# A change to a kernel

A Trainium2 kernel in Tile for eight cores. Each change is traced through the code before it is run; then its result is given, and at the end why.

## The inputs

From the reference program:

~~~python
kernel_name = 'mk_perceiver_d1_seqx_r4_c0166e'
~~~

The reference program's inputs, by name, type and shape, before any split over the cores:

~~~text
x: bfloat16 [8, 64, 256]
ctx_768: bfloat16 [8, 1601, 192]
L0_xattn_Wq: bfloat16 [256, 1024]
L0_xattn_Wk: bfloat16 [192, 1024]
L0_xattn_Wv: bfloat16 [192, 1024]
L0_xattn_Wo: bfloat16 [1024, 256]
L0_xattn_bo: bfloat16 [256]
L0_attn_norm_w: bfloat16 [256]
L0_attn_x_proj_w: bfloat16 [144, 256]
L0_attn_dt_proj_w: bfloat16 [256, 16]
L0_attn_dt_proj_b: bfloat16 [256]
L0_attn_A_log: bfloat16 [256, 64]
L0_attn_D: bfloat16 [256]
L0_attn_out_proj_w: bfloat16 [256, 256]
L0_ffn_weight: bfloat16 [256, 256]
L0_ffn_bias: bfloat16 [256]
~~~

## The kernel

This version passes the check below. Lines that stand in the diff are not repeated here, as marked.

~~~python
from concourse import mybir
BF = mybir.dt.bfloat16
F = mybir.dt.float32
I32 = mybir.dt.int32
# ... lines 5 to 13 stand in the diff
def kernel(tc, ins, outs):
    nc = tc.nc
    V, S, G, T = nc.vector, nc.scalar, nc.gpsimd, nc.tensor
# ... lines 17 to 179 stand in the diff
        V.tensor_scalar(sc[:], am[:], 1.0 / 7.5, 1e-30, op0=OP.mult, op1=OP.max)
        rc = tl([p, nb], F, "rc" + tag)
        V.reciprocal(rc[:], sc[:])
        v = tl([p, nb, 32], F, "v" + tag)
        V.tensor_tensor(v[:], src, rc[:].unsqueeze(2).to_broadcast([p, nb, 32]), op=OP.mult)
        m = tl([p, nb, 32], F, "m" + tag)
        V.tensor_scalar(m[:].bitcast(I32), v[:].bitcast(I32), 0x7F800000, None, op0=OP.bitwise_and)
        V.tensor_scalar(m[:], m[:], 1.0, 1.5 * 2.0 ** 20, op0=OP.max, op1=OP.mult)
# ... lines 188 to 389 stand in the diff
        cc.remote_dma_broadcast_einops(every[:], mine[:], remote_sem=recv, repeat="R p f -> S p R f")
        cc.wait_inc(recv, 16, acquire=[every[:]])
    nc.sync.dma_start(out=out[:, :, :].rearrange("b q d -> q b d"), in_=every[:])
    sb_cm.__exit__(None, None, None)
~~~

## The check

Each version is built for the chip and then run in the instruction-level simulator with its race detector on. The run must end, and the outputs must be finite and agree with the reference within bounds. A version can fail by a data race, a semaphore race, a deadlock, NaN or inf, wrong values, a read of memory that it has not written, or a refusal by the build. The simulator fills memory that was never written with NaN and refuses most reads of bytes that still belong to an earlier tile. Tile gives a tile its slot at its first write; tiles of one tag take their slots in the order in which the code first writes them, while other ready work may be reordered; a deadlock over slots is found when the kernel is built.

## Change 1, to the kernel above

~~~diff
--- before.py
+++ after.py
@@ -5,9 +5,11 @@
 ACT = mybir.ActivationFunctionType
 OP = mybir.AluOpType
 AX = mybir.AxisListType
-N_KEY = 1601
 KT = 13
-LAST = N_KEY - 12 * 128
+LAST = 1601 - 12 * 128
+NQ = 32
+PW = 416
+C0 = 16
 def input_shard_spec():
     b = ("core_a", "core_b", "hbm")
     return {"x": (b, None, None), "ctx_768": (b, None, None)}
@@ -17,163 +19,181 @@
     out = outs[0]
     sb_cm = tc.sbuf_pool(name="sb", bufs=1)
     sb = sb_cm.__enter__()
+    ps_cm = tc.psum_pool(name="ps", bufs=1)
+    ps = ps_cm.__enter__()
+    tiles = {}
     def tl(shape, dt, name):
-        return sb.tile(shape, dt, name=name)
+        if name not in tiles:
+            tiles[name] = sb.tile(shape, dt, name=name)
+        return tiles[name]
+    def pt(shape, dt, name, tag="gen", bufs=4):
+        return ps.tile(shape, dt, name=name, tag=tag, bufs=bufs)
     S.preload_act_table_set("natural_log_exp_and_others")
     x_in = tl([64, 256], BF, "x_in")
-    ctx = tl([128, KT, 200], BF, "ctx")
+    ctx = tl([128, 6, PW], BF, "ctx")
+    ctxl = tl([LAST, 200], BF, "ctxl")
     wq = tl([128, 2, 1024], BF, "wq")
-    wkA = tl([128, 1024], BF, "wkA")
-    wkB = tl([64, 1024], BF, "wkB")
-    wvA = tl([128, 1024], BF, "wvA")
-    wvB = tl([128, 1024], BF, "wvB")
+    wk = tl([96, 2, 1024], BF, "wk")
+    wv = tl([96, 2, 1024], BF, "wv")
     wo = tl([128, 8, 256], BF, "wo")
     bo = tl([1, 256], BF, "bo")
     nw = tl([128, 2], BF, "nw")
-    xpw0 = tl([128, 256], BF, "xpw0")
-    xpw1 = tl([16, 256], BF, "xpw1")
+    xpd = tl([16, 256], BF, "xpd")
+    xbc = tl([128, 256], BF, "xbc")
     dtw = tl([128, 2, 16], BF, "dtw")
-    dtb = tl([128, 2], BF, "dtb")
+    dtb = tl([1, 256], BF, "dtb")
     alog = tl([128, 2, 64], BF, "alog")
     dD = tl([128, 2], BF, "dD")
     opw = tl([128, 2, 256], BF, "opw")
     fw = tl([128, 2, 256], BF, "fw")
     fb = tl([1, 256], BF, "fb")
-    nc.sync.dma_start(out=x_in[:], in_=ins["x"][0, :, :])
+    def row(nm):
+        return ins[nm][:].rearrange("(o d) -> o d", o=1)
     cx = ins["ctx_768"]
-    nc.scalar.dma_start(out=wkA[:], in_=ins["L0_xattn_Wk"][0:128, :])
-    nc.scalar.dma_start(out=wkB[:], in_=ins["L0_xattn_Wk"][128:192, :])
-    nc.sync.dma_start(out=wq[:], in_=ins["L0_xattn_Wq"][:, :].rearrange("(k p) f -> p k f", p=128))
-    main = cx[0, 0:1536, :].rearrange("(p t) c -> p t c", p=128)
-    nc.sync.dma_start(out=ctx[:, 0:6, 0:192], in_=main[:, 0:6, :])
-    nc.scalar.dma_start(out=ctx[:, 6:12, 0:192], in_=main[:, 6:12, :])
-    nc.sync.dma_start(out=ctx[0:LAST, 12, 0:192], in_=cx[0, 1536:1601, :])
-    G.dma_start(out=alog[:], in_=ins["L0_attn_A_log"][:, :].rearrange("(k p) n -> p k n", p=128))
-    G.dma_start(out=xpw0[:], in_=ins["L0_attn_x_proj_w"][0:128, :])
-    G.dma_start(out=xpw1[:], in_=ins["L0_attn_x_proj_w"][128:144, :])
-    G.dma_start(out=dtw[:], in_=ins["L0_attn_dt_proj_w"][:, :].rearrange("(k p) r -> p k r", p=128))
-    G.dma_start(out=opw[:], in_=ins["L0_attn_out_proj_w"][:, :].rearrange("(k p) d -> p k d", p=128))
-    G.dma_start(out=fw[:], in_=ins["L0_ffn_weight"][:, :].rearrange("(k p) d -> p k d", p=128))
-    for t, nm in ((nw, "L0_attn_norm_w"), (dtb, "L0_attn_dt_proj_b"), (dD, "L0_attn_D")):
-        with nc.allow_non_contiguous_dma(reason="small vectors"):
-            G.dma_start(out=t[:], in_=ins[nm][:].rearrange("(k p) -> p k", p=128))
-    G.dma_start(out=bo[:], in_=ins["L0_xattn_bo"][:].rearrange("(o d) -> o d", o=1))
-    G.dma_start(out=fb[:], in_=ins["L0_ffn_bias"][:].rearrange("(o d) -> o d", o=1))
-    nc.sync.dma_start(out=wvA[:], in_=ins["L0_xattn_Wv"][0:128, :])
-    nc.sync.dma_start(out=wvB[0:64, :], in_=ins["L0_xattn_Wv"][128:192, :])
-    nc.sync.dma_start(out=wo[:], in_=ins["L0_xattn_Wo"][:, :].rearrange("(k p) d -> p k d", p=128))
+    main = cx[0, 0:1536, :].rearrange("(p t) c -> p (t c)", p=128)
+    D = nc.sync.dma_start
+    D(out=x_in[:], in_=ins["x"][0, :, :])
+    D(out=wk[:], in_=ins["L0_xattn_Wk"][:, :].rearrange("(k p) f -> p k f", p=96))
+    D(out=wq[:], in_=ins["L0_xattn_Wq"][:, :].rearrange("(k p) f -> p k f", p=128))
+    for i in range(2):
+        D(out=ctx[:, 3 * i:3 * i + 3, C0:C0 + 384],
+          in_=main[:, 1152 * i:1152 * i + 1152].rearrange("p (t c) -> p t c", c=384))
+    D(out=ctxl[:, 1:193], in_=cx[0, 1536:1601, :])
+    D(out=xpd[:], in_=ins["L0_attn_x_proj_w"][0:16, :])
+    D(out=xbc[:], in_=ins["L0_attn_x_proj_w"][16:144, :])
+    D(out=dtw[:], in_=ins["L0_attn_dt_proj_w"][:, :].rearrange("(k p) r -> p k r", p=128))
+    D(out=opw[:], in_=ins["L0_attn_out_proj_w"][:, :].rearrange("(k p) d -> p k d", p=128))
+    with nc.allow_non_contiguous_dma(reason="small vectors"):
+        D(out=nw[:], in_=ins["L0_attn_norm_w"][:].rearrange("(k p) -> p k", p=128))
+        D(out=dD[:], in_=ins["L0_attn_D"][:].rearrange("(k p) -> p k", p=128))
+    D(out=wv[:], in_=ins["L0_xattn_Wv"][:, :].rearrange("(k p) f -> p k f", p=96))
+    D(out=wo[:], in_=ins["L0_xattn_Wo"][:, :].rearrange("(k p) d -> p k d", p=128))
+    D(out=bo[:], in_=row("L0_xattn_bo"))
+    D(out=dtb[:], in_=row("L0_attn_dt_proj_b"))
+    D(out=alog[:], in_=ins["L0_attn_A_log"][:, :].rearrange("(k p) n -> p k n", p=128))
+    D(out=fw[:], in_=ins["L0_ffn_weight"][:, :].rearrange("(k p) d -> p k d", p=128))
+    D(out=fb[:], in_=row("L0_ffn_bias"))
+    eps = tl([64, 3], F, "eps")
+    G.memset(eps[:, 0:1], 1e-5)
+    G.memset(eps[:, 1:2], 1e-11)
     idf = tl([128, 128], F, "idf")
     G.memset(idf[:], 0.0)
     G.affine_select(out=idf[:], in_=idf[:], compare_op=OP.not_equal, fill=1.0, base=0,
                     pattern=[[-1, 128]], channel_multiplier=1)
     idb = tl([128, 128], BF, "idb")
     G.tensor_copy(idb[:], idf[:])
+    G.memset(ctx[:, :, C0 - 1:C0], 1.0)
+    G.memset(ctx[:, :, C0 + 384:C0 + 385], 1.0)
+    G.memset(ctxl[:, 0:1], 1.0)
     ones1 = tl([1, 64], BF, "ones1")
     G.memset(ones1[:], 1.0)
-    G.memset(ctx[:, :, 192:193], 1.0)
-    G.memset(wvB[64:128, :], 0.0)
-    ctxTA = tl([128, KT, 128], BF, "ctxTA")
-    ctxTB = tl([128, KT, 128], BF, "ctxTB")
-    G.memset(ctxTB[64:128], 0.0)
-    qtA = tl([128, 1024], BF, "qtA")
-    qtB = tl([128, 1024], BF, "qtB")
-    G.memset(qtB[64:128, :], 0.0)
-    utA = tl([128, 1024], BF, "utA")
-    utB = tl([128, 1024], BF, "utB")
-    G.memset(utB[64:128, :], 0.0)
-    def ln_stats(src, tag):
-        st = tl([64, 6], F, "st" + tag)
-        V.bn_stats(st[:], src)
-        mv = tl([64, 2], F, "mv" + tag)
-        V.bn_aggr(mv[:], st[:])
-        return mv
-    epsln = tl([64, 1], F, "epsln")
-    G.memset(epsln[:], 1e-5)
-    epsrms = tl([64, 1], F, "epsrms")
-    G.memset(epsrms[:], 1e-6)
-    def rsqrt(src, eps, tag):
-        r = tl([64, 1], F, "rs" + tag)
-        S.activation(r[:], src, ACT.Ln, bias=eps[:])
-        S.activation(r[:], r[:], ACT.Exp, scale=-0.5)
-        return r
-    ps1_cm = tc.psum_pool(name="ps1", bufs=1, reuse_waits="tile")
-    ps1 = ps1_cm.__enter__()
-    mv = ln_stats(x_in[:], "1")
-    rstd = rsqrt(mv[:, 1:2], epsln, "1")
+    onec = tl([128, 1], F, "onec")
+    G.memset(onec[:], 1.0)
+    def ctx_rows(kt, n, aug):
+        if kt == 12:
+            return ctxl[0:n, 0:193] if aug else ctxl[0:n, 1:193]
+        o = C0 + 192 * (kt % 2)
+        if not aug:
+            return ctx[0:n, kt // 2, o:o + 192]
+        return ctx[0:n, kt // 2, o - 1:o + 192] if kt % 2 == 0 else ctx[0:n, kt // 2, o:o + 193]
+    def rows_of(kt):
+        return 128 if kt < 12 else LAST
+    st1 = tl([64, 6], F, "st1")
+    V.bn_stats(st1[:], x_in[:])
+    mv1 = tl([64, 2], F, "mv1")
+    V.bn_aggr(mv1[:], st1[:])
+    rs1 = tl([64, 1], F, "rs1")
+    S.activation(rs1[:], mv1[:, 1:2], ACT.Ln, bias=eps[:, 0:1])
+    S.activation(rs1[:], rs1[:], ACT.Exp, scale=-0.5)
     xn1 = tl([64, 256], BF, "xn1")
-    V.tensor_scalar(xn1[:], x_in[:], mv[:, 0:1], rstd[:], op0=OP.subtract, op1=OP.mult)
-    px = ps1.tile([128, 2, 64], BF, name="tr", bufs=2)
+    V.tensor_scalar(xn1[:], x_in[:], mv1[:, 0:1], rs1[:], op0=OP.subtract, op1=OP.mult)
+    px = pt([128, 2, 64], BF, "px")
     for k in range(2):
         T.transpose(px[:, k, :], xn1[:, k * 128:(k + 1) * 128], idb[0:64, 0:64])
     xn1T = tl([128, 2, 64], BF, "xn1T")
     V.tensor_copy(xn1T[:], px[:])
     wkT = tl([128, 8, 192], BF, "wkT")
     for g in range(2):
-        pw = ps1.tile([128, 4, 192], BF, name="tr", bufs=2)
+        pw = pt([128, 4, 192], BF, "pw")
         for i in range(4):
             hp = 4 * g + i
-            T.transpose(pw[:, i, 0:128], wkA[:, hp * 128:(hp + 1) * 128], idb[:])
-            T.transpose(pw[:, i, 128:192], wkB[:, hp * 128:(hp + 1) * 128], idb[0:64, 0:64])
-        S.activation(wkT[:, 4 * g:4 * g + 4, :], pw[:], ACT.Copy)
-    pq = ps1.tile([128, 8, 64], F, name="pq")
+            for k in range(2):
+                T.transpose(pw[:, i, k * 96:(k + 1) * 96], wk[:, k, hp * 128:(hp + 1) * 128], idb[0:96, 0:96])
+        (S.copy if g else V.tensor_copy)(wkT[:, 4 * g:4 * g + 4, :], pw[:])
+    pq = pt([128, 8, 64], F, "pq")
     for hp in range(8):
         for k in range(2):
             T.matmul(pq[:, hp, :], lhsT=wq[:, k, hp * 128:(hp + 1) * 128], rhs=xn1T[:, k, :],
                      start=(hp == 0 and k == 0), stop=(k == 1), skip_group_check=True)
     qT = tl([128, 8, 64], BF, "qT")
-    V.tensor_copy(qT[:], pq[:])
-    pqa = ps1.tile([128, 2, 8, 64], F, name="pqa")
-    pqb = ps1.tile([64, 2, 8, 64], F, name="pqb")
-    for hp in range(8):
+    V.tensor_copy(qT[:, 0:4], pq[:, 0:4])
+    V.tensor_copy(qT[:, 4:8], pq[:, 4:8])
+    qt = [tl([96, 2, 2, 8, NQ], BF, "qt%d" % i) for i in range(2)]
+    for k in range(2):
         for h2 in range(2):
+            pqt = pt([96, 8, 64], F, "pqt")
             r = slice(h2 * 64, h2 * 64 + 64)
-            T.matmul(pqa[:, h2, hp, :], lhsT=wkT[r, hp, 0:128], rhs=qT[r, hp, :],
-                     start=(hp == 0), stop=True, skip_group_check=True)
-    for hp in range(8):
-        for h2 in range(2):
-            r = slice(h2 * 64, h2 * 64 + 64)
-            T.matmul(pqb[:, h2, hp, :], lhsT=wkT[r, hp, 128:192], rhs=qT[r, hp, :],
-                     start=(hp == 0), stop=True, skip_group_check=True)
-    V.tensor_copy(qtA[:], pqa[:].rearrange("p a b q -> p (a b q)"))
-    S.activation(qtB[0:64, :], pqb[:].rearrange("p a b q -> p (a b q)"), ACT.Copy)
-    for g, (k0, k1) in enumerate(((0, 5), (5, 10), (10, 13))):
-        pt = ps1.tile([128, 5, 192], BF, name="tr", bufs=2)
+            for hp in range(8):
+                T.matmul(pqt[:, hp, :], lhsT=wkT[r, hp, k * 96:(k + 1) * 96], rhs=qT[r, hp, :],
+                         start=(hp == 0), stop=True, skip_group_check=True)
+            for i in range(2):
+                (V.tensor_copy if h2 else S.copy)(qt[i][:, k, h2], pqt[:, :, i * NQ:(i + 1) * NQ])
+    ctxT = tl([96, 2, KT * 128], BF, "ctxT")
+    for g, (k0, k1) in enumerate(((0, 4), (4, 8), (8, 12), (12, 13))):
+        pc = pt([96, 2, 4, 128], BF, "pc")
         for kt in range(k0, k1):
-            n = 128 if kt < 12 else LAST
-            T.transpose(pt[:, kt - k0, 0:n], ctx[0:n, kt, 0:128], idb[0:n, 0:n])
-        if k1 == 13:
-            V.tensor_copy(ctxTA[:, k0:12, :], pt[:, 0:2, 0:128])
-            V.tensor_copy(ctxTA[:, 12, 0:LAST], pt[:, 2, 0:LAST])
-        else:
-            V.tensor_copy(ctxTA[:, k0:k1, :], pt[:, 0:k1 - k0, 0:128])
-    for g, (k0, k1) in enumerate(((0, 7), (7, 13))):
-        pt = ps1.tile([64, 7, 128], BF, name="tr", bufs=2)
-        for kt in range(k0, k1):
-            n = 128 if kt < 12 else LAST
-            T.transpose(pt[:, kt - k0, 0:n], ctx[0:n, kt, 128:192], idb[0:n, 0:n])
-        if k1 == 13:
-            S.activation(ctxTB[0:64, k0:12, :], pt[:, 0:5, :], ACT.Copy)
-            S.activation(ctxTB[0:64, 12, 0:LAST], pt[:, 5, 0:LAST], ACT.Copy)
-        else:
-            S.activation(ctxTB[0:64, k0:k1, :], pt[:, 0:k1 - k0, :], ACT.Copy)
-    opwT = tl([128, 2, 256], BF, "opwT")
-    po = ps1.tile([128, 2, 256], BF, name="tr", bufs=2)
-    for k in range(2):
-        for o in range(2):
-            T.transpose(po[:, k, o * 128:(o + 1) * 128], opw[:, o, k * 128:(k + 1) * 128], idb[:])
-    V.tensor_copy(opwT[:], po[:])
-    xpwT = tl([128, 2, 144], BF, "xpwT")
-    pp = ps1.tile([128, 2, 144], BF, name="tr", bufs=2)
-    for k in range(2):
-        T.transpose(pp[:, k, 0:128], xpw0[:, k * 128:(k + 1) * 128], idb[:])
-        T.transpose(pp[:, k, 128:144], xpw1[:, k * 128:(k + 1) * 128], idb[0:16, 0:16])
-    V.tensor_copy(xpwT[:], pp[:])
-    dtwT = tl([16, 2, 128], BF, "dtwT")
-    pd = ps1.tile([16, 2, 128], BF, name="tr", bufs=2)
-    for k in range(2):
-        T.transpose(pd[:, k, :], dtw[:, k, :], idb[:])
-    V.tensor_copy(dtwT[:], pd[:])
-    def quantize(src, p, nb, dst, tag, eng=V):
+            n = rows_of(kt)
+            for k in range(2):
+                T.transpose(pc[:, k, kt - k0, 0:n], ctx_rows(kt, n, False)[:, k * 96:(k + 1) * 96], idb[0:n, 0:n])
+        w = (k1 - k0) * 128 if k1 < 13 else LAST
+        V.tensor_copy(ctxT[:, 0, k0 * 128:k0 * 128 + w], pc[:, 0].rearrange("p a b -> p (a b)")[:, 0:w])
+        S.copy(ctxT[:, 1, k0 * 128:k0 * 128 + w], pc[:, 1].rearrange("p a b -> p (a b)")[:, 0:w])
+    def prep_scan_weights():
+        nwf = tl([128, 2], F, "nwf")
+        G.tensor_copy(nwf[:], nw[:])
+        xbcT = tl([128, 2, 128], BF, "xbcT")
+        pp = pt([128, 2, 128], BF, "pp")
+        for k in range(2):
+            T.transpose(pp[:, k, :], xbc[:, k * 128:(k + 1) * 128], idb[:])
+        for k in range(2):
+            V.tensor_scalar(xbcT[:, k, :], pp[:, k, :], nwf[:, k:k + 1], None, op0=OP.mult)
+        dtwT = tl([16, 256], BF, "dtwT")
+        pd = pt([16, 2, 128], BF, "pd")
+        for k in range(2):
+            T.transpose(pd[:, k, :], dtw[:, k, :], idb[:])
+        V.tensor_copy(dtwT[:], pd[:].rearrange("p k d -> p (k d)"))
+        wdl = tl([128, 2, 256], BF, "wdl")
+        pl = pt([128, 2, 256], F, "pl")
+        for k in range(2):
+            T.matmul(pl[:, k, :], lhsT=xpd[:, k * 128:(k + 1) * 128], rhs=dtwT[:], start=True, stop=True,
+                     skip_group_check=True)
+        for k in range(2):
+            V.tensor_scalar(wdl[:, k, :], pl[:, k, :], nwf[:, k:k + 1], None, op0=OP.mult)
+        opwT = tl([128, 2, 256], BF, "opwT")
+        po = pt([128, 2, 256], BF, "po")
+        for k in range(2):
+            for o in range(2):
+                T.transpose(po[:, k, o * 128:(o + 1) * 128], opw[:, o, k * 128:(k + 1) * 128], idb[:])
+        V.tensor_copy(opwT[:], po[:])
+        expA = tl([128, 2, 64], BF, "expA")
+        S.activation(expA[:], alog[:], ACT.Exp)
+        m32 = tl([128, 32], BF, "m32")
+        m8 = tl([128, 8], BF, "m8")
+        mg = tl([128, 8], F, "mg")
+        with nc.allow_low_precision(reason="zeros and ones"):
+            V.tensor_reduce(m32[:], idf[:].rearrange("p (g j) -> p j g", g=4), axis=AX.X, op=OP.add)
+            V.tensor_reduce(m8[:], idf[:].rearrange("p (g j) -> p j g", g=16), axis=AX.X, op=OP.add)
+        V.tensor_reduce(mg[:], idf[:].rearrange("p (h g j) -> p g h j", h=2, g=8), axis=AX.XY, op=OP.add)
+        mk1 = tl([128, 32, 34], BF, "mk1")
+        mk2 = tl([128, 8, 32], BF, "mk2")
+        G.tensor_copy(mk1[:], m32[:].unsqueeze(2).to_broadcast([128, 32, 34]))
+        G.tensor_copy(mk2[:], m8[:].unsqueeze(2).to_broadcast([128, 8, 32]))
+        for i in range(2):
+            G.memset(tl([128, 4, 128], BF, "lb%d" % i)[:], 0.0)
+            G.memset(tl([128, NQ, 2], BF, "cbd%d" % i)[:], 0.0)
+            G.memset(tl([128, 2, 64], BF, "uT%d" % i)[:], 0.0)
+            G.memset(tl([128, 2, 34], BF, "dtr%d" % i)[:], 1e36)
+    def quantize(src, p, nb, dst, tag):
         am = tl([p, nb], F, "am" + tag)
         V.tensor_reduce(am[:], src, axis=AX.X, op=OP.max, apply_absolute_value=True)
         sc = tl([p, nb], F, "sc" + tag)
@@ -188,202 +208,271 @@
         V.scalar_tensor_tensor(v[:], v[:], -(2.0 ** -20), m[:], op0=OP.add, op1=OP.add)
         V.tensor_tensor(v[:], v[:], m[:], op=OP.subtract)
         V.tensor_tensor(dst, v[:], sc[:].unsqueeze(2).to_broadcast([p, nb, 32]), op=OP.mult)
-    wd = tl([128, 2, 256], BF, "wd")
-    quantize(fw[:].rearrange("p k (b e) -> p (k b) e", e=32), 128, 16,
-             wd[:].rearrange("p k (b e) -> p (k b) e", e=32), "w")
-    wdT = tl([128, 2, 256], BF, "wdT")
-    po = ps1.tile([128, 2, 256], BF, name="tr", bufs=2)
-    for k in range(2):
-        for o in range(2):
-            T.transpose(po[:, k, o * 128:(o + 1) * 128], wd[:, o, k * 128:(k + 1) * 128], idb[:])
-    V.tensor_copy(wdT[:], po[:])
-    ps1_cm.__exit__(None, None, None)
-    m32 = tl([128, 32], BF, "m32")
-    with nc.allow_low_precision(reason="zeros and ones"):
-        V.tensor_reduce(m32[:], idf[:].rearrange("p (g j) -> p j g", g=4), axis=AX.X, op=OP.add)
-    mk1 = tl([128, 32, 64], BF, "mk1")
-    mk2 = tl([128, 32, 128], BF, "mk2")
-    G.tensor_copy(mk1[:], m32[:].unsqueeze(2).to_broadcast([128, 32, 64]))
-    G.tensor_copy(mk2[:], m32[:].unsqueeze(2).to_broadcast([128, 32, 128]))
-    expA = tl([128, 2, 64], BF, "expA")
-    S.activation(expA[:], alog[:], ACT.Exp)
-    lb = tl([128, 2, 128], BF, "lb")
-    G.memset(lb[:], 0.0)
-    cbd = tl([128, 64, 2], BF, "cbd")
-    G.memset(cbd[:], 0.0)
-    dtbf = tl([128, 2], F, "dtbf")
-    G.tensor_copy(dtbf[:], dtb[:])
-    ps2_cm = tc.psum_pool(name="ps2", bufs=1, reuse_waits="tile")
-    ps2 = ps2_cm.__enter__()
-    U = ps2.tile([128, 4, 2, 256], F, name="U")
-    for kt in range(KT):
-        n = 128 if kt < 12 else LAST
-        s = ps2.tile([128, 1024], F, name="s", bufs=2)
+    def prep_ffn_weights():
+        wd = tl([128, 2, 256], BF, "wd")
+        quantize(fw[:].rearrange("p k (b e) -> p (k b) e", e=32), 128, 16,
+                 wd[:].rearrange("p k (b e) -> p (k b) e", e=32), "w")
+        wdT = tl([128, 2, 256], BF, "wdT")
+        po = pt([128, 2, 256], BF, "po")
+        for k in range(2):
+            for o in range(2):
+                T.transpose(po[:, k, o * 128:(o + 1) * 128], wd[:, o, k * 128:(k + 1) * 128], idb[:])
+        V.tensor_copy(wdT[:], po[:])
+    den = tl([128, 8], F, "den")
+    def new_u():
+        return [pt([128, 2, 256], F, "U", tag="u", bufs=2) for _ in range(2)]
+    def ucol(kt):
+        return slice(1, 194) if kt % 2 else slice(0, 193)
+    def attend(i):
+        U = new_u()
+        for kt in range(KT):
+            n = rows_of(kt)
+            s = pt([128, 512], F, "s", tag="s", bufs=2)
+            for k in range(2):
+                T.matmul(s[0:n, :], lhsT=ctxT[:, k, kt * 128:kt * 128 + n],
+                         rhs=qt[i][:, k].rearrange("p a b q -> p (a b q)"), start=(k == 0), stop=(k == 1))
+            p = sb.tile([128, 512], BF, name="p", bufs=4)
+            S.activation(p[0:n, :], s[0:n, :], ACT.Exp, scale=0.125)
+            for j in range(4):
+                T.matmul(U[j // 2][:, j % 2, ucol(kt)], lhsT=p[0:n, j * 128:(j + 1) * 128],
+                         rhs=ctx_rows(kt, n, True), start=(kt == 0 and j % 2 == 0), stop=(kt == KT - 1),
+                         skip_group_check=True)
+        return U
+    def attend_max(i):
+        U = new_u()
+        for j in range(4):
+            qcols = qt[i][:].rearrange("p k a b q -> p k (a b q)")
+            mx = tl([128, 4], F, "rowmax")
+            sp = []
+            for b in range(4):
+                w = min(512, 1601 - 512 * b)
+                s = pt([128, 512], F, "smax")
+                for k in range(2):
+                    T.matmul(s[:, 0:w], lhsT=qcols[:, k, j * 128:(j + 1) * 128],
+                             rhs=ctxT[:, k, 512 * b:512 * b + w], start=(k == 0), stop=(k == 1))
+                V.tensor_reduce(mx[:, b:b + 1], s[:, 0:w], axis=AX.X, op=OP.max)
+                sp.append(s)
+            nm = tl([128, 1], F, "nm")
+            V.tensor_reduce(nm[:], mx[:], axis=AX.X, op=OP.max)
+            V.tensor_scalar(nm[:], nm[:], -0.125, None, op0=OP.mult)
+            pr = tl([128, 1601], BF, "pr")
+            for b in range(4):
+                w = min(512, 1601 - 512 * b)
+                S.activation(pr[:, 512 * b:512 * b + w], sp[b][:, 0:w], ACT.Exp, bias=nm[:], scale=0.125)
+            for kt in range(KT):
+                n = rows_of(kt)
+                pp = pt([128, 128], BF, "pp", tag="s", bufs=2)
+                T.transpose(pp[0:n, :], pr[:, kt * 128:kt * 128 + n], idb[:])
+                p = tl([128, 128], BF, "pT%d" % (kt % 2))
+                V.tensor_copy(p[0:n, :], pp[0:n, :])
+                T.matmul(U[j // 2][:, j % 2, ucol(kt)], lhsT=p[0:n, :], rhs=ctx_rows(kt, n, True),
+                         start=(kt == 0 and j % 2 == 0), stop=(kt == KT - 1), skip_group_check=True)
+        return U
+    x1 = tl([64, 256], F, "x1")
+    yx = tl([128, 2, 64], BF, "yx")
+    def finish_attention(i, U):
+        rows = slice(i * NQ, (i + 1) * NQ)
+        rden = tl([128, 4], F, "rden%d" % i)
+        un = [tl([128, 2, 192], BF, "un%d%d" % (i, b)) for b in range(2)]
+        for b in range(2):
+            dd = den[:, i * 4 + 2 * b:i * 4 + 2 * b + 2]
+            V.tensor_reduce(dd, U[b][:, :, 0:194:193], axis=AX.X, op=OP.add)
+            V.reciprocal(rden[:, 2 * b:2 * b + 2], dd)
+        for jj in range(2):
+            V.tensor_scalar(un[0][:, jj, :], U[0][:, jj, 1:193], rden[:, jj:jj + 1], None, op0=OP.mult)
+            S.activation(un[1][:, jj, :], U[1][:, jj, 1:193], ACT.Copy, scale=rden[:, 2 + jj:3 + jj])
+        uT = tl([96, 2, 16, NQ], BF, "uTa%d" % i)
+        for k in range(2):
+            pu = pt([96, 4, 128], BF, "pu")
+            for j in range(4):
+                T.transpose(pu[:, j, :], un[j // 2][:, j % 2, k * 96:(k + 1) * 96], idb[:])
+            (S.copy if k else V.tensor_copy)(uT[:, k].rearrange("p h q -> p (h q)"),
+                                             pu[:].rearrange("p a b -> p (a b)"))
+        poT = pt([128, 8, NQ], F, "poT")
+        for k in range(2):
+            for hp in range(8):
+                for h2 in range(2):
+                    h = 2 * hp + h2
+                    T.matmul(poT[h2 * 64:h2 * 64 + 64, hp, :], lhsT=wv[:, k, h * 64:(h + 1) * 64],
+                             rhs=uT[:, k, h2 * 8 + hp, :], start=(k == 0 and hp == 0), stop=(k == 1),
+                             skip_group_check=True)
+        oT = tl([128, 8, NQ], BF, "oT%d" % i)
+        V.tensor_copy(oT[:], poT[:])
+        p1 = pt([64, 256], F, "p1")
+        T.matmul(p1[rows], lhsT=ones1[:, 0:NQ], rhs=bo[:], start=True, stop=False)
+        T.matmul(p1[rows], lhsT=idb[0:64, rows], rhs=x_in[:], start=False, stop=False)
+        for hp in range(8):
+            T.matmul(p1[rows], lhsT=oT[:, hp, :], rhs=wo[:, hp, :], start=False, stop=(hp == 7))
+        return p1
+    def scan_front(i, p1):
+        rows = slice(i * NQ, (i + 1) * NQ)
+        n = str(i)
+        st = tl([64, 6], F, "st2")
+        V.bn_stats(st[rows], p1[rows])
+        mv = tl([64, 2], F, "mv2")
+        V.bn_aggr(mv[rows], st[rows])
+        fac = tl([64, 2], F, "fac")
+        S.activation(fac[rows, 1:2], mv[rows, 1:2], ACT.Ln, bias=eps[rows, 1:2], scale=1.0 + 1e-6)
+        S.activation(fac[rows, 0:1], mv[rows, 1:2], ACT.Ln, bias=eps[rows, 0:1])
+        S.activation(fac[rows], fac[rows], ACT.Exp, scale=-0.5)
+        xr = tl([64, 256], BF, "xr")
+        V.tensor_scalar(xr[rows], p1[rows], mv[rows, 0:1], fac[rows, 1:2], op0=OP.subtract, op1=OP.mult)
+        S.copy(x1[rows], p1[rows])
+        ln2 = tl([64, 256], BF, "ln2")
+        G.tensor_scalar(ln2[rows], x1[rows], mv[rows, 0:1], fac[rows, 0:1], op0=OP.subtract, op1=OP.mult)
+        px = pt([128, 2, NQ], BF, "pxr")
+        for k in range(2):
+            T.transpose(px[:, k, :], xr[rows, k * 128:(k + 1) * 128], idb[rows, rows])
+        xrT = tl([128, 2, NQ], BF, "xrT" + n)
+        V.tensor_copy(xrT[:], px[:])
+        wdl, xbcT = tiles["wdl"], tiles["xbcT"]
+        pdt = pt([128, 2, NQ], F, "pdt")
+        for kk in range(2):
+            T.matmul(pdt[:, kk, :], lhsT=dtb[:, kk * 128:(kk + 1) * 128], rhs=ones1[:, 0:NQ],
+                     start=(kk == 0), stop=False, skip_group_check=True)
+            for k in range(2):
+                T.matmul(pdt[:, kk, :], lhsT=wdl[:, k, kk * 128:(kk + 1) * 128], rhs=xrT[:, k, :],
+                         start=False, stop=(k == 1), skip_group_check=True)
+        pbc = pt([128, 128], F, "pbc")
         for h in range(2):
-            c = slice(h * 512, h * 512 + 512)
-            T.matmul(s[0:n, c], lhsT=ctxTA[:, kt, 0:n], rhs=qtA[:, c], start=True, stop=False)
+            for k in range(2):
+                T.matmul(pbc[h * 64:h * 64 + NQ, 0:64], lhsT=xrT[:, k, :], rhs=xbcT[:, k, 0:64],
+                         start=(k == 0), stop=(k == 1), skip_group_check=True)
         for h in range(2):
-            c = slice(h * 512, h * 512 + 512)
-            T.matmul(s[0:n, c], lhsT=ctxTB[:, kt, 0:n], rhs=qtB[:, c], start=False, stop=True)
-        p = sb.tile([128, 1024], BF, name="p", bufs=3)
-        S.activation(p[0:n, :], s[0:n, :], ACT.Exp, scale=0.125)
-        for j in range(8):
-            T.matmul(U[:, j // 2, j % 2, 0:193], lhsT=p[0:n, j * 128:(j + 1) * 128], rhs=ctx[0:n, kt, 0:193],
-                     start=(kt == 0 and j % 2 == 0), stop=(kt == KT - 1), skip_group_check=True)
-    rden = tl([128, 8], F, "rden")
-    V.reciprocal(rden[:].rearrange("p (a b) -> p a b", b=2), U[:, :, :, 192])
-    un = tl([128, 8, 192], BF, "un")
-    for j in range(8):
-        if j % 2 == 0:
-            V.tensor_scalar(un[:, j, :], U[:, j // 2, j % 2, 0:192], rden[:, j:j + 1], None, op0=OP.mult)
-        else:
-            S.activation(un[:, j, :], U[:, j // 2, j % 2, 0:192], ACT.Copy, scale=rden[:, j:j + 1])
-    ps2_cm.__exit__(None, None, None)
-    ps3_cm = tc.psum_pool(name="ps3", bufs=1, reuse_waits="tile")
-    ps3 = ps3_cm.__enter__()
-    pua = ps3.tile([128, 1024], BF, name="pua")
-    pub = ps3.tile([64, 1024], BF, name="pub")
-    for j in range(8):
-        T.transpose(pua[:, j * 128:(j + 1) * 128], un[:, j, 0:128], idb[:])
-        T.transpose(pub[:, j * 128:(j + 1) * 128], un[:, j, 128:192], idb[:])
-    V.tensor_copy(utA[:], pua[:])
-    S.activation(utB[0:64, :], pub[:], ACT.Copy)
-    poT = ps3.tile([128, 8, 64], F, name="poT")
-    for kk, (w, u) in enumerate(((wvA, utA), (wvB, utB))):
-        for hp in range(8):
-            for h2 in range(2):
-                h = 2 * hp + h2
-                T.matmul(poT[h2 * 64:h2 * 64 + 64, hp, :], lhsT=w[:, h * 64:(h + 1) * 64],
-                         rhs=u[:, (h2 * 8 + hp) * 64:(h2 * 8 + hp) * 64 + 64],
-                         start=(kk == 0 and hp == 0), stop=(kk == 1), skip_group_check=True)
-    oT = tl([128, 8, 64], BF, "oT")
-    V.tensor_copy(oT[:], poT[:])
-    p1 = ps3.tile([64, 256], F, name="p1")
-    T.matmul(p1[:], lhsT=ones1[:], rhs=bo[:], start=True, stop=False)
-    T.matmul(p1[:], lhsT=idb[0:64, 0:64], rhs=x_in[:], start=False, stop=False)
-    for hp in range(8):
-        T.matmul(p1[:], lhsT=oT[:, hp, :], rhs=wo[:, hp, :], start=False, stop=(hp == 7))
-    mv2 = ln_stats(p1[:], "2")
-    rstd2 = rsqrt(mv2[:, 1:2], epsln, "2")
-    x1 = tl([64, 256], F, "x1")
-    S.activation(x1[:], p1[:], ACT.Copy)
-    ln2 = tl([64, 256], BF, "ln2")
-    V.tensor_scalar(ln2[:], p1[:], mv2[:, 0:1], rstd2[:], op0=OP.subtract, op1=OP.mult)
-    ms = tl([64, 1], F, "ms")
-    V.tensor_scalar(ms[:], mv2[:, 1:2], rstd2[:], rstd2[:], op0=OP.mult, op1=OP.mult)
-    rr = rsqrt(ms[:], epsrms, "r")
-    xr = tl([64, 256], BF, "xr")
-    V.tensor_scalar(xr[:], ln2[:], rr[:], None, op0=OP.mult)
-    pt2 = ps3.tile([128, 4, 64], BF, name="pt2")
-    for k in range(2):
-        T.transpose(pt2[:, 2 + k, :], xr[:, k * 128:(k + 1) * 128], idb[0:64, 0:64])
-    for k in range(2):
-        T.transpose(pt2[:, k, :], ln2[:, k * 128:(k + 1) * 128], idb[0:64, 0:64])
-    xnT = tl([128, 2, 64], BF, "xnT")
-    V.tensor_tensor(xnT[:], pt2[:, 2:4, :], nw[:].unsqueeze(2).to_broadcast([128, 2, 64]), op=OP.mult)
-    xD = tl([128, 2, 64], F, "xD")
-    V.tensor_tensor(xD[:], pt2[:, 0:2, :], dD[:].unsqueeze(2).to_broadcast([128, 2, 64]), op=OP.mult)
-    ppr = ps3.tile([128, 256], F, name="ppr")
-    for k in range(2):
-        T.matmul(ppr[0:16, 0:64], lhsT=xpwT[:, k, 0:16], rhs=xnT[:, k, :], start=(k == 0), stop=(k == 1))
-    dlo = tl([16, 64], BF, "dlo")
-    V.tensor_copy(dlo[:], ppr[0:16, 0:64])
-    pdt = ps3.tile([128, 2, 64], F, name="pua")
-    for k in range(2):
-        T.matmul(pdt[:, k, :], lhsT=dtwT[:, k, :], rhs=dlo[:], start=True, stop=True)
-    pbc = ps3.tile([128, 2, 64], F, name="pub")
-    for h in range(2):
-        for k in range(2):
-            T.matmul(pbc[h * 64:h * 64 + 64, 0, :], lhsT=xnT[:, k, :], rhs=xpwT[:, k, 16:80],
-                     start=(k == 0), stop=(k == 1))
-    for h in range(2):
-        for k in range(2):
-            T.matmul(pbc[h * 64:h * 64 + 64, 1, :], lhsT=xpwT[:, k, 80:144], rhs=xnT[:, k, :],
-                     start=(k == 0), stop=(k == 1))
-    z = tl([128, 2, 64], F, "z")
-    for k in range(2):
-        V.tensor_scalar(z[:, k, :], pdt[:, k, :], dtbf[:, k:k + 1], None, op0=OP.add)
-    ez = tl([128, 2, 64], F, "ez")
-    V.scalar_tensor_tensor(ez[:], z[:], -1.0, z[:], op0=OP.mult, op1=OP.min)
-    S.activation(ez[:], ez[:], ACT.Exp)
-    S.activation(ez[:], ez[:], ACT.Ln, bias=1.0)
-    dt = tl([128, 2, 64], BF, "dt")
-    V.scalar_tensor_tensor(dt[:], z[:], 0.0, ez[:], op0=OP.max, op1=OP.add)
-    for h in range(2):
-        for g in range(2):
-            r = slice(h * 64 + g * 32, h * 64 + g * 32 + 32)
-            S.activation(lb[r, g, h * 64:h * 64 + 64], pbc[r, 0, :], ACT.Copy)
-    for h in range(2):
-        S.activation(cbd[h * 64:h * 64 + 64, :, h], pbc[h * 64:h * 64 + 64, 1, :], ACT.Copy)
-    uT = tl([128, 2, 64], BF, "uT")
-    V.tensor_tensor(uT[:], dt[:], xnT[:], op=OP.mult)
-    pu = ps3.tile([128, 128], BF, name="pt2")
-    T.transpose(pu[:], uT[:].rearrange("p k t -> p (k t)"), idb[:])
-    u = tl([128, 128], BF, "u")
-    S.activation(u[:], pu[:], ACT.Copy)
-    dtr = tl([128, 2, 64], BF, "dtr")
-    V.tensor_copy(dtr[:], dt[:])
-    V.memset(dtr[:, :, 0:1], 1e36)
-    bd1 = tl([128, 2, 32, 64], BF, "bd1")
-    for k in range(2):
-        V.tensor_tensor(bd1[:, k], mk1[:], dtr[:, k, :].unsqueeze(1).to_broadcast([128, 32, 64]), op=OP.mult)
-    bd2 = tl([128, 32, 128], BF, "bd2")
-    V.tensor_tensor(bd2[:], mk2[:], u[:].unsqueeze(1).to_broadcast([128, 32, 128]), op=OP.mult)
-    ps3_cm.__exit__(None, None, None)
-    ps4_cm = tc.psum_pool(name="ps4", bufs=1, reuse_waits="tile")
-    ps4 = ps4_cm.__enter__()
-    H = tl([128, 128, 64], BF, "H")
-    px2 = ps4.tile([64, 256], F, name="px2")
-    T.matmul(px2[:], lhsT=idf[0:64, 0:64], rhs=x1[:], start=True, stop=False)
-    for ch in range(8):
-        r = slice((ch // 2) * 32, (ch // 2) * 32 + 32)
-        e = sb.tile([128, 16, 64], BF, name="e", bufs=3)
+            for k in range(2):
+                T.matmul(pbc[h * 64:h * 64 + 64, 64:64 + NQ], lhsT=xbcT[:, k, 64:128], rhs=xrT[:, k, :],
+                         start=False, stop=(k == 1), skip_group_check=True)
+        az = tl([128, 2, NQ], F, "az" + n)
+        S.activation(az[:], pdt[:], ACT.Abs)
+        S.activation(az[:], az[:], ACT.Exp, scale=-1.0)
+        S.activation(az[:], az[:], ACT.Ln, bias=1.0)
+        dtr = tiles["dtr" + n]
+        o = 1 - i
+        V.scalar_tensor_tensor(dtr[:, :, 1:NQ + 1 - o], pdt[:, :, o:], 0.0, az[:, :, o:], op0=OP.max, op1=OP.add)
+        dt = tl([128, 2, NQ], BF, "dt" + n)
+        V.scalar_tensor_tensor(dt[:], pdt[:], 0.0, az[:], op0=OP.max, op1=OP.add)
+        xw = tl([128, 2, NQ], BF, "xw" + n)
+        G.tensor_tensor(xw[:], xrT[:], nw[:].unsqueeze(2).to_broadcast([128, 2, NQ]), op=OP.mult)
+        uT = tiles["uT" + n]
+        V.tensor_tensor(uT[:, :, 0:NQ], dt[:], xw[:], op=OP.mult)
+        pu = pt([128, 128], BF, "puu")
+        T.transpose(pu[:], uT[:].rearrange("p k t -> p (k t)"), idb[:])
+        u = tl([128, 128], BF, "u" + n)
+        S.copy(u[:], pu[:])
+        lb, cbd, mg = tiles["lb" + n], tiles["cbd" + n], tiles["mg"]
+        for h in range(2):
+            r = slice(h * 64, h * 64 + NQ)
+            V.tensor_tensor(lb[r, :, h * 64:h * 64 + 64], pbc[r, 0:64].unsqueeze(1).to_broadcast([NQ, 4, 64]),
+                            mg[r, 0:4].unsqueeze(2).to_broadcast([NQ, 4, 64]), op=OP.mult)
+        for h in range(2):
+            r = slice(h * 64, h * 64 + 64)
+            S.copy(cbd[r, :, h], pbc[r, 64:64 + NQ])
+        return ln2
+    def scan(i):
+        n = str(i)
+        seg = NQ + i
+        mk1, mk2, expA = tiles["mk1"], tiles["mk2"], tiles["expA"]
+        dtr, u, lb = tiles["dtr" + n], tiles["u" + n], tiles["lb" + n]
+        H = tl([128, 128, seg], BF, "H" + n)
+        for jb in range(4):
+            j0 = jb * 8
+            bd1 = sb.tile([128, 2, 8, 34], BF, name="bd1", bufs=2)
+            V.tensor_tensor(bd1[:, :, :, 0:seg], mk1[:, j0:j0 + 8, 0:seg].unsqueeze(1).to_broadcast([128, 2, 8, seg]),
+                            dtr[:, :, 0:seg].unsqueeze(2).to_broadcast([128, 2, 8, seg]), op=OP.mult)
+            bd2 = sb.tile([128, 8, 4, 8], BF, name="bd2", bufs=2)
+            uv = u[:].rearrange("p (r j) -> p r j", r=4)[:, :, j0:j0 + 8]
+            V.tensor_tensor(bd2[:], mk2[:].rearrange("p t (r j) -> p t r j", r=4),
+                            uv.unsqueeze(1).to_broadcast([128, 8, 4, 8]), op=OP.mult)
+            for r in range(4):
+                rs = slice(r * 32, r * 32 + 32)
+                d0 = r * 32 + j0
+                pa = pt([128, 8, seg], F, "pa")
+                for k in range(2):
+                    T.matmul(pa[k * 64:k * 64 + 64], lhsT=expA[rs, k, :], rhs=bd1[rs, k, :, 0:seg],
+                             start=True, stop=True, tile_position=(r * 32, k * 64))
+                e = sb.tile([128, 8 * seg], BF, name="e", bufs=4)
+                S.activation(e[:], pa[:].rearrange("p d t -> p (d t)"), ACT.Exp, scale=-1.0)
+                pb = pt([128, 8, seg], F, "pb")
+                if i:
+                    T.matmul(pb[:, :, 0], lhsT=idb[:], rhs=tiles["H0"][:, d0:d0 + 8, NQ - 1],
+                             start=True, stop=True, skip_group_check=True)
+                for g in range(4):
+                    T.matmul(pb[:, :, i + g * 8:i + g * 8 + 8].rearrange("p d t -> p t d"), lhsT=lb[:, g, :],
+                             rhs=bd2[:, :, r, :], start=(g == 0 and not i), stop=True, skip_group_check=True)
+                V.tensor_tensor_scan(H[:, d0:d0 + 8, :].rearrange("p d t -> p (d t)"), e[:],
+                                     pb[:].rearrange("p d t -> p (d t)"), 0.0, op0=OP.mult, op1=OP.add)
+        return H
+    def scan_out(i, H, ln2):
+        rows = slice(i * NQ, (i + 1) * NQ)
+        pl = pt([128, 2, NQ], BF, "pl2")
+        for k in range(2):
+            T.transpose(pl[:, k, :], ln2[rows, k * 128:(k + 1) * 128], idb[rows, rows])
+        xD = tl([128, 2, NQ], F, "xD%d" % i)
+        V.tensor_tensor(xD[:], pl[:], dD[:].unsqueeze(2).to_broadcast([128, 2, NQ]), op=OP.mult)
+        cbd = tiles["cbd%d" % i]
+        yT = pt([128, NQ, 2], F, "yT")
+        for t in range(NQ):
+            T.matmul(yT[:, t, :], lhsT=H[:, :, t + i], rhs=cbd[:, t, :], start=True, stop=True, skip_group_check=True)
+        V.tensor_tensor(yx[:, :, rows], yT[:].rearrange("p t k -> p k t"), xD[:], op=OP.add)
+    mine = tl([64, 256], BF, "mine")
+    def finish():
+        px2 = pt([64, 256], F, "px2")
+        T.matmul(px2[:], lhsT=idf[0:64, 0:64], rhs=x1[:], start=True, stop=False)
+        for k in range(2):
+            T.matmul(px2[:], lhsT=yx[:, k, :], rhs=tiles["opwT"][:, k, :], start=False, stop=(k == 1))
+        st = tl([64, 6], F, "st3")
+        V.bn_stats(st[:], px2[:])
+        mv = tl([64, 2], F, "mv3")
+        V.bn_aggr(mv[:], st[:])
+        rs = tl([64, 1], F, "rs3")
+        S.activation(rs[:], mv[:, 1:2], ACT.Ln, bias=eps[:, 0:1])
+        S.activation(rs[:], rs[:], ACT.Exp, scale=-0.5)
+        x2 = tl([64, 256], F, "x2")
+        S.copy(x2[:], px2[:])
+        ln3 = tl([64, 256], F, "ln3")
+        V.tensor_scalar(ln3[:], px2[:], mv[:, 0:1], rs[:], op0=OP.subtract, op1=OP.mult)
+        xd = tl([64, 256], BF, "xd")
+        quantize(ln3[:].rearrange("p (b e) -> p b e", e=32), 64, 8,
+                 xd[:].rearrange("p (b e) -> p b e", e=32), "x")
+        pxd = pt([128, 2, 64], BF, "pxd")
+        for k in range(2):
+            T.transpose(pxd[:, k, :], xd[:, k * 128:(k + 1) * 128], idb[0:64, 0:64])
+        xdT = tl([128, 2, 64], BF, "xdT")
+        V.tensor_copy(xdT[:], pxd[:])
+        pf = pt([64, 256], F, "pf")
+        T.matmul(pf[:], lhsT=idf[0:64, 0:64], rhs=x2[:], start=True, stop=False)
+        T.matmul(pf[:], lhsT=ones1[:], rhs=fb[:], start=False, stop=False)
+        for k in range(2):
+            T.matmul(pf[:], lhsT=xdT[:, k, :], rhs=tiles["wdT"][:, k, :], start=False, stop=(k == 1))
+        V.tensor_copy(mine[:], pf[:])
+    def after_attention(i, U):
+        return scan_front(i, finish_attention(i, U))
+    U0 = attend(0)
+    prep_scan_weights()
+    l0 = after_attention(0, U0)
+    U1 = attend(1)
+    l1 = after_attention(1, U1)
+    okd = tl([128, 8], F, "okd")
+    V.tensor_scalar(okd[:], den[:], 1e-18, None, op0=OP.is_ge)
+    V.scalar_tensor_tensor(okd[:], den[:], 1e18, okd[:], op0=OP.is_le, op1=OP.mult)
+    okm = tl([128, 1], F, "okm")
+    V.tensor_reduce(okm[:], okd[:], axis=AX.X, op=OP.min)
+    pok = pt([1, 1], F, "pok")
+    T.matmul(pok[:], lhsT=okm[:], rhs=onec[:], start=True, stop=True)
+    oki = tl([1, 1], I32, "oki")
+    V.tensor_copy(oki[:], pok[:])
+    H0 = scan(0)
+    prep_ffn_weights()
+    scan_out(0, H0, l0)
+    scan_out(1, scan(1), l1)
+    finish()
+    good = nc.values_load(oki[0:1, 0:1], min_val=0, max_val=128)
+    with tc.If(good < 128):
         for i in range(2):
-            pa = ps4.tile([128, 8, 64], F, name="pa", bufs=2)
-            for k in range(2):
-                j0 = (ch % 2) * 16 + i * 8
-                T.matmul(pa[k * 64:k * 64 + 64], lhsT=expA[r, k, :], rhs=bd1[r, k, j0:j0 + 8, :],
-                         start=True, stop=True, tile_position=(r.start, k * 64))
-            S.activation(e[:, i * 8:i * 8 + 8, :], pa[:], ACT.Exp, scale=-1.0)
-        pb = ps4.tile([128, 16, 64], F, name="pb", bufs=2)
-        for i in range(2):
-            d0 = ch * 16 + i * 8
-            for g in range(2):
-                T.matmul(pb[:, i * 8:i * 8 + 8, g * 32:g * 32 + 32].rearrange("p d t -> p t d"),
-                         lhsT=lb[:, g, :], rhs=bd2[:, :, d0:d0 + 8], start=(g == 0), stop=(g == 1),
-                         skip_group_check=True)
-        V.tensor_tensor_scan(H[:, ch * 16:ch * 16 + 16, :].rearrange("p d t -> p (d t)"),
-                             e[:].rearrange("p d t -> p (d t)"), pb[:].rearrange("p d t -> p (d t)"),
-                             0.0, op0=OP.mult, op1=OP.add)
-    yT = ps4.tile([128, 64, 2], F, name="yT")
-    for t in range(64):
-        T.matmul(yT[:, t, :], lhsT=H[:, :, t], rhs=cbd[:, t, :], start=True, stop=True, skip_group_check=True)
-    yx = tl([128, 2, 64], BF, "yx")
-    V.tensor_tensor(yx[:], yT[:].rearrange("p t k -> p k t"), xD[:], op=OP.add)
-    for k in range(2):
-        T.matmul(px2[:], lhsT=yx[:, k, :], rhs=opwT[:, k, :], start=False, stop=(k == 1))
-    mv3 = ln_stats(px2[:], "3")
-    rstd3 = rsqrt(mv3[:, 1:2], epsln, "3")
-    x2 = tl([64, 256], F, "x2")
-    S.activation(x2[:], px2[:], ACT.Copy)
-    ln3 = tl([64, 256], F, "ln3")
-    V.tensor_scalar(ln3[:], px2[:], mv3[:, 0:1], rstd3[:], op0=OP.subtract, op1=OP.mult)
-    xd = tl([64, 256], BF, "xd")
-    quantize(ln3[:].rearrange("p (b e) -> p b e", e=32), 64, 8,
-             xd[:].rearrange("p (b e) -> p b e", e=32), "x")
-    pxd = ps4.tile([128, 2, 64], BF, name="yT")
-    for k in range(2):
-        T.transpose(pxd[:, k, :], xd[:, k * 128:(k + 1) * 128], idb[0:64, 0:64])
-    xdT = tl([128, 2, 64], BF, "xdT")
-    V.tensor_copy(xdT[:], pxd[:])
-    pf = ps4.tile([64, 256], F, name="px2")
-    T.matmul(pf[:], lhsT=idf[0:64, 0:64], rhs=x2[:], start=True, stop=False)
-    T.matmul(pf[:], lhsT=ones1[:], rhs=fb[:], start=False, stop=False)
-    for k in range(2):
-        T.matmul(pf[:], lhsT=xdT[:, k, :], rhs=wdT[:, k, :], start=False, stop=(k == 1))
-    mine = tl([64, 256], BF, "mine")
-    V.tensor_copy(mine[:], pf[:])
-    ps4_cm.__exit__(None, None, None)
+            ln2 = after_attention(i, attend_max(i))
+            scan_out(i, scan(i), ln2)
+        finish()
+    ps_cm.__exit__(None, None, None)
     every = tl([64, 8, 256], BF, "every")
     with tc.collective(replica_groups=[list(range(8))], shared_outs=[every[:]], sems=1) as cc:
         (recv,) = cc.sems
~~~

### Trace

1. Hunks in order.
 (a) Constants: `NQ`, `PW`, `C0`.
 (b) `tl` caches by name. One PSUM pool has tags gen (4), u (2) and s (2). Loads are reshaped: ctx [128,6,416], ctxl, wk/wv [96,2,1024].
 (c) Transposes, pq/pqt and ctxT use gen.
 (d) Weight prep and masks mk1, mk2, mg; preset lb, cbd, uT, dtr.
 (e) `attend`, `attend_max`, `finish_attention`, per half i of 32 queries.
 (f) `scan_front` (pdt, pbc), `scan` with a carried state, `scan_out`, `finish`.
 (g) Denominator test, `values_load`, `tc.If`. The collective is unchanged.

2. Does PSUM fit? The tags hold 4+2+2 = 8 slots. The largest tiles are pq [128,8,64] F = 2048 B, pc 2·4·128·2 = 2048 B, U 2·256·4 = 2048 B and s = 2048 B. Each is one bank, so exactly eight banks. SBUF is well under its limit: H0 and H1 are 8192 + 8448 B, ctxT 6656 B, and the rest are a few KiB each.

3. Can the slots deadlock? `attend(1)` needs both u slots. U0's last readers sit in `finish_attention(0, U0)`, earlier in the code. `attend_max` holds four smax tiles in gen and takes pp from tag s, so no fifth gen tile is needed there. In `finish`, px2 is read before pxd and pf need more than two further slots. No cycle appears.

4. Context packing. A slot has a one at column 15, two tokens in 16..399, and a one at 400. Even kt reads [15:208] into U 0:193; odd kt reads [208:401] into 1:194; kt=12 reads ctxl 0:193 into 0:193. Values always land in U 1..192. Denominators land in columns 0 and 193, summed by `U[b][:, :, 0:194:193]`. At kt=0, j=0 the start clears all quadrants (M=128). Column 193 is first met at kt=1 with a clear bit, hence an overwrite. This is sound.

5. ctxT: does the last group run odd? n=65 two-byte elements, so the Trainium skill's PSUM page has the 66th half-word zeroed. That half-word lies inside pc, and only `[:, 0:w]` with w=65 is copied, to columns 1536:1601. Harmless.

6. Query folding. pqt for each (k, h2) is its own tile, so row tiles 0 and 64 never share a bank. qt column order is h2, hp, q, so block j holds four hp of h2=j//2. After transposing, uT index j*4+hp4 equals `h2 * 8 + hp`, which is what the poT matmul reads. poT starts at hp=0, k=0 for both h2, and M=64 covers quadrants 0-1 and 2-3. All four quadrants are cleared, then columns 0..255 are written.

7. p1 and the norm. p1[rows] has M=32, starts on the bias matmul, and is read only at those rows. fac column 1 is (var(1+1e-6)+1e-11)^-0.5, which equals the old LN followed by RMS. Eps columns 0 and 1 are both written.

8. pdt: start at kk=0 with M=128 clears everything. The kk=1 bias finds clear bits and overwrites. wdl folds norm weight, x_proj and dt_proj consistently.

9. pbc, first group: `T.matmul(pbc[h * 64:h * 64 + NQ, 0:64], ... start=(k == 0)`. h=0 writes partitions 0..31 and h=1 writes 64..95. The second group is `pbc[h * 64:h * 64 + 64, 64:64 + NQ]` with `start=False`, on partitions 0..63 and 64..127. Which start clears partitions 32..63 and 96..127? The PSUM page gives the zero region as the bank times the quadrants the matmul writes, here quadrants 0 and 2 only. No other start touches pbc, so quadrants 1 and 3 keep the bank's earlier bits.

10. What are those bits? Gen tiles in order: px 0, pw 1-2, pq 3, pqt 4-7, pc 8-11, pp 12, pd 13, pl 14, po 15, pu 16-17, poT 18, p1 19, pxr 20, pdt 21, pbc 22. With slots taken in turn, 22 mod 4 = 2 = 18 mod 4, so the earlier tenant is poT. It set bits on all quadrants for columns 0..255, and columns 64..95 hold hp=2. The k=0 matmul of C therefore adds to poT's hp=2 numbers on partitions 32..63 and 96..127, and k=1 adds again. For i=1: puu 23, pu 24-25, poT 26, p1 27, pxr 28, pdt 29, pbc 30. The tenant is poT again.

11. Could another slot save it? If pbc took pxr's slot, that transpose would have cleared the bits. In poT's slot nothing does. The free-slot policy is not printed, but poT's slot is the longest free one.

12. Do the polluted values reach the output? `S.copy(cbd[r, :, h], pbc[r, 64:64 + NQ])` has r 64 partitions wide, so state indices 32..63 of C are wrong. cbd feeds `yT`, then yx, px2 and the output. The stale data is finite attention output, so no NaN. The copied bytes were written by pbc's own matmuls, so the later read is of the tile's own bytes.

13. Remaining scan. lb reads only the 32 written rows. mg selects (p%64)//8 and mk2 selects p%8, so `lb`·`bd2` yields B·u at t=8g+t'. pa has both k on one row tile and distinct columns. For i=1, position 0 has dtr=1e36, so e=0, and pb[:,:,0] is H0's last state through idb with start=True. Then g runs with start False on clear bits. This holds.

14. The branch. okm sums to 128 when every denominator lies in [1e-18, 1e18], so the block is skipped for ordinary scores. oki is written by V before `values_load`.

15. Weighing: the one fault found is the uncleared quadrants 1 and 3 under pbc's C group, which add old poT numbers with no error raised. It could escape if the slot order differs, if the simulator clears more than those quadrants, or if the effect is below tolerance. The forecast is finite but wrong values.

Verdict before the run: it gives wrong values (chance of passing: 30 in 100).

### Result

The version read memory that it had not written, or went out of bounds.

~~~text
concourse.bass_interp.WorkerFailure: Worker process crashed during simulation: 1 (exit code 1), 2 (exit code 1), 3 (exit code 1), 4 (exit code 1), 5 (exit code 1), 6 (exit code 1), 7 (exit code 1), 8 (exit code 1)
Worker 1 raised RuntimeError: Attempt to read data for psum tensor pbc_567 (id: 38) accessed memory that's potentially conflicting with
- poT_496 (line 30, id: 34)
(The other workers' errors are in this exception's `raised`, and on stderr.)
~~~

## Trying a fix

Steps 9 and 10 found this: `pbc_567` is read where bytes are still `poT_496`'s, by the C group's accumulation. Issuing C first, with `start=(k == 0)` over 64 partitions per `h`, clears all four quadrants; B then needs `start=False`, or it would clear quadrants 0 and 2 again.

~~~diff
--- before.py
+++ after.py
@@ -337,9 +337,9 @@
         for h in range(2):
             for k in range(2):
-                T.matmul(pbc[h * 64:h * 64 + NQ, 0:64], lhsT=xrT[:, k, :], rhs=xbcT[:, k, 0:64],
+                T.matmul(pbc[h * 64:h * 64 + 64, 64:64 + NQ], lhsT=xbcT[:, k, 64:128], rhs=xrT[:, k, :],
                          start=(k == 0), stop=(k == 1), skip_group_check=True)
         for h in range(2):
             for k in range(2):
-                T.matmul(pbc[h * 64:h * 64 + 64, 64:64 + NQ], lhsT=xbcT[:, k, 64:128], rhs=xrT[:, k, :],
+                T.matmul(pbc[h * 64:h * 64 + NQ, 0:64], lhsT=xrT[:, k, :], rhs=xbcT[:, k, 0:64],
                          start=False, stop=(k == 1), skip_group_check=True)
         az = tl([128, 2, NQ], F, "az" + n)
~~~

The two C starts cover partitions 0..63 and 64..127, so every bit of the bank is clear before B. C sets bits only in columns 64..95; B's k=0 overwrites columns 0..63 and its k=1 adds. The tile's size and slot count stay the same, and both readers keep their columns. The remaining risk is a later fault in the scan, the branch or the tolerances that this crash hid. Chance of passing: 80 in 100.

The patched version passed the check.

The run confirms that the two C starts remove the refused read and that the values agree within bounds; the patched version was not run on a chip. It cures the fault, adds no wait and gives up no part of the change. "B then needs `start=False`" is false: C's sums are complete by then, and a start clears bits, not data. "Every bit of the bank is clear before B" holds only outside columns 64..95.

## Why change 1 failed

The deciding rule is the PSUM page of the Trainium skill: a start clears written bits only on the quadrants that its matmul writes, and a matmul without one adds where a bit is set. Before the change, both groups were 64 partitions tall and each had `start=(k == 0)`. By that page a chip would be harmed too: stale sums would enter C for states 32..63, with no error (not run).

The trace in hindsight. Steps 9 and 10 found the right lines and the right earlier tile, and their recount holds: `poT` is gen tile 18 and `pbc` 22, four apart in four slots.

Step 12 stopped short: "The copied bytes were written by pbc's own matmuls, so the later read is of the tile's own bytes." That holds for the `S.copy` into `cbd`, but the step considered only this copy as a read and skipped the accumulating matmul itself. With `start=False` on set bits, the k=0 matmul must read the old sum, and step 10 had already shown whose it was. The check's text says that the simulator refuses most reads of bytes that still belong to an earlier tile. The refusal comes before any value can reach an output, so the class was a read of memory not written, not wrong values.

Step 15 builds its forecast on that omission. "Finite but wrong" describes what a chip would likely give, not how this check stops. One of its escapes, that the simulator might clear more quadrants, had no printed support. The patched version passed with only the order of the two groups and their starts changed, which bears out steps 9 and 10.

To carry over. When a matmul group drops its start in a shared PSUM bank, check that a start issued there since the previous tile's last matmul covered every 32-partition quadrant it writes; where none did, the previous tile left the bits set and nothing has written the new tile's bytes there since (a memset to 0, say), its first accumulation reads the previous tile's bytes, and here this check reported that read before any wrong value.
